# Filling the constant-one key rows of the attention stacks: from Pool memsets to DMA copies of a small ones tile

A Trainium2 kernel in raw Bass, reviewed for correctness before it was run.

## The reference

~~~python
import numpy as np
import jax
import jax.numpy as jnp
def _softmax(x, axis=-1):
    return jax.nn.softmax(x, axis=axis)
def _gelu(x):
    return jax.nn.gelu(x, approximate=True)
def _silu(x):
    return jax.nn.silu(x)
def _sigmoid(x):
    return jax.nn.sigmoid(x)
def _layernorm(x, axis=-1, eps=1e-05):
    m = jnp.mean(x, axis=axis, keepdims=True)
    v = jnp.var(x, axis=axis, keepdims=True)
    return (x - m) / jnp.sqrt(v + eps)
def _scatter_add(tgt, idx, src, axis=0):
    return tgt.at[idx].add(src)
def _segment_sum(src, seg, n):
    return jax.ops.segment_sum(src, seg, n)
kernel_name = 'mk_macaron_d1_jaxref_r4_edfe48'
def setup_inputs(seed: int=0):
    np.random.seed(seed)
    _w = jnp.asarray
    def _L0_attn_setup():
        import jax, jax.numpy as jnp
        import numpy as np
        B, T, D = (2, 512, 256)
        H = 16
        HD = D // H
        WINDOW = 128
        N_GLOBAL = 1
        SCALE = 1.0 / np.sqrt(HD)
        def _attend_mask(T):
            idx = jnp.arange(T)
            dist = jnp.abs(idx[:, None] - idx[None, :])
            attend = dist <= WINDOW
            glb = idx < N_GLOBAL
            attend = attend | glb[:, None] | glb[None, :]
            return attend
        key = jax.random.key(seed)
        ks = jax.random.split(key, 5)
        scale_w = 1.0 / np.sqrt(D)
        return {'x': jax.random.normal(ks[0], (B, T, D), dtype=jnp.float32), 'Wq': jax.random.normal(ks[1], (D, D), dtype=jnp.float32) * scale_w, 'Wk': jax.random.normal(ks[2], (D, D), dtype=jnp.float32) * scale_w, 'Wv': jax.random.normal(ks[3], (D, D), dtype=jnp.float32) * scale_w, 'Wo': jax.random.normal(ks[4], (D, D), dtype=jnp.float32) * scale_w}
    _L0_attn_in = _L0_attn_setup()
    def _L0_ffn_setup():
        import jax, jax.numpy as jnp
        import numpy as np
        CAPACITY_FACTOR = 1.25
        key = jax.random.key(seed)
        ks = jax.random.split(key, 6)
        B, S, H, E = (4, 1024, 256, 8)
        scale = 1.0 / np.sqrt(H)
        return {'tokens': jax.random.normal(ks[0], (B, S, H), dtype=jnp.float32), 'gate_w': jax.random.normal(ks[1], (E, H), dtype=jnp.float32) * scale, 'w1': jax.random.normal(ks[2], (E, H, H), dtype=jnp.float32) * scale, 'b1': jax.random.normal(ks[3], (E, H), dtype=jnp.float32) * 0.01, 'w2': jax.random.normal(ks[4], (E, H, H), dtype=jnp.float32) * scale, 'b2': jax.random.normal(ks[5], (E, H), dtype=jnp.float32) * 0.01}
    _L0_ffn_in = _L0_ffn_setup()
    _d = {'L0_attn_x': _L0_attn_in['x'], 'L0_attn_Wq': _L0_attn_in['Wq'], 'L0_attn_Wk': _L0_attn_in['Wk'], 'L0_attn_Wv': _L0_attn_in['Wv'], 'L0_attn_Wo': _L0_attn_in['Wo'], 'L0_ffn_gate_w': _L0_ffn_in['gate_w'], 'L0_ffn_w1': _L0_ffn_in['w1'], 'L0_ffn_b1': _L0_ffn_in['b1'], 'L0_ffn_w2': _L0_ffn_in['w2'], 'L0_ffn_b2': _L0_ffn_in['b2']}
    _x0 = _d['L0_attn_x']
    _d['L0_attn_x'] = jax.random.normal(jax.random.fold_in(jax.random.key(seed), 1), (4, 2048, 256), dtype=_x0.dtype)
    del _x0
    return _d
def reference(L0_attn_x, L0_attn_Wq, L0_attn_Wk, L0_attn_Wv, L0_attn_Wo, L0_ffn_gate_w, L0_ffn_w1, L0_ffn_b1, L0_ffn_w2, L0_ffn_b2):
    def _L0_attn_ref(x, Wq, Wk, Wv, Wo):
        import jax, jax.numpy as jnp
        import numpy as np
        B, T, D = (2, 512, 256)
        H = 16
        HD = D // H
        WINDOW = 128
        N_GLOBAL = 1
        SCALE = 1.0 / np.sqrt(HD)
        def _attend_mask(T):
            idx = jnp.arange(T)
            dist = jnp.abs(idx[:, None] - idx[None, :])
            attend = dist <= WINDOW
            glb = idx < N_GLOBAL
            attend = attend | glb[:, None] | glb[None, :]
            return attend
        Bb, Tt, Dd = x.shape
        q = (x @ Wq.T).reshape(Bb, Tt, H, HD).transpose(0, 2, 1, 3)
        k = (x @ Wk.T).reshape(Bb, Tt, H, HD).transpose(0, 2, 1, 3)
        v = (x @ Wv.T).reshape(Bb, Tt, H, HD).transpose(0, 2, 1, 3)
        attend = _attend_mask(Tt)
        logits = jnp.einsum('bhqd,bhkd->bhqk', q, k) * SCALE
        logits = jnp.where(attend[None, None, :, :], logits, -jnp.inf)
        weights = jax.nn.softmax(logits, axis=-1)
        weights = jnp.nan_to_num(weights)
        out = jnp.einsum('bhqk,bhkd->bhqd', weights, v)
        out = out.transpose(0, 2, 1, 3).reshape(Bb, Tt, Dd)
        return out @ Wo.T
    def _L0_ffn_ref(tokens, gate_w, w1, b1, w2, b2):
        import jax, jax.numpy as jnp
        import numpy as np
        CAPACITY_FACTOR = 1.25
        B, S, H = tokens.shape
        E = gate_w.shape[0]
        N = B * S
        cap = int(CAPACITY_FACTOR * N / E)
        x = tokens.reshape(N, H)
        probs = jax.nn.softmax(x @ gate_w.T, axis=-1)
        top2_w, top2_idx = jax.lax.top_k(probs, 2)
        a_e = top2_idx.reshape(-1)
        a_w = top2_w.reshape(-1)
        tok_id = jnp.arange(2 * N) // 2
        counts = jnp.bincount(a_e, length=E)
        keep = counts <= cap
        valid = keep[a_e]
        onehot = jax.nn.one_hot(a_e, E, dtype=jnp.int32)
        pos = jnp.take_along_axis(jnp.cumsum(onehot, axis=0) - 1, a_e[:, None], axis=1)[:, 0]
        p = jnp.where(valid, jnp.minimum(pos, cap - 1), cap)
        x_a = x[tok_id]
        buf = jnp.zeros((E, cap + 1, H), dtype=x.dtype).at[a_e, p].set(x_a)
        h = jax.nn.silu(jnp.einsum('ech,efh->ecf', buf, w1) + b1[:, None, :])
        y = jnp.einsum('ecf,egf->ecg', h, w2) + b2[:, None, :]
        contrib = y[a_e, p] * (a_w * valid.astype(x.dtype))[:, None]
        out = contrib.reshape(N, 2, H).sum(axis=1)
        return out.reshape(B, S, H)
    x = L0_attn_x
    x = x + 0.5 * _L0_ffn_ref(_layernorm(x, axis=-1), L0_ffn_gate_w, L0_ffn_w1, L0_ffn_b1, L0_ffn_w2, L0_ffn_b2)
    x = x + _L0_attn_ref(_layernorm(x, axis=-1), L0_attn_Wq, L0_attn_Wk, L0_attn_Wv, L0_attn_Wo)
    x = x + 0.5 * _L0_ffn_ref(_layernorm(x, axis=-1), L0_ffn_gate_w, L0_ffn_w1, L0_ffn_b1, L0_ffn_w2, L0_ffn_b2)
    return x
_drawn_inputs = setup_inputs
def setup_inputs(seed=0):
    import zlib
    import numpy as np
    out = dict(_drawn_inputs(seed))
    spreads = {}
    factors = {}
    for name, (base, spread) in spreads.items():
        noise = np.random.default_rng([zlib.crc32(name.encode()), seed]).standard_normal(out[name].shape)
        drawn = base * np.exp(spread * noise) if base else spread * noise
        out[name] = jnp.asarray(drawn.astype(out[name].dtype))
    for name, factor in factors.items():
        out[name] = (out[name] * factor).astype(out[name].dtype)
    return out
~~~

## The kernel before

This version failed with a data race:

~~~text
RaceCondition: Serialization hazard (Pool instruction with Q7 core 6 writing SBUF partitions 96-111 then Pool instruction with Q7 core 0 writing SBUF partitions 96-111): the earlier instruction is Pool instruction #35 and engine Pool is only synchronized with Pool instructions through #34 when the current instruction issues; two Q7 cores both reading, or both writing, the same 16 SBUF partitions at the same time can corrupt data and hang the Pool engine (seen on trn2 hardware). Make the Pool engine wait for the earlier instruction's completion before it issues the current one.
Earlier instruction:
I-23350 :  PL TensorTensor wait:S[piece2_ready]>=5 out=[dt.bfloat16@pieces0_set+1024:[[1536, 128], [1, 512]]] in=[dt.float32@rest_set:[[512, 128], [1, 512]], dt.bfloat16@pieces0_set+512:[[1536, 128], [1, 512]]] op=AluOpType.subtract  update:S[piece3_ready]++1
Current instruction:
I-23351 :  PL Memset out=[dt.bfloat16@k_stack0_set+884736:[[9216, 3], [1, 2304]]] mode=Const constant=16256  update:S[k_ones]++1
~~~

Parts that the change does not touch are left out, as marked.

~~~python
import concourse.bass as bass
from concourse import mybir
from contextlib import ExitStack
FP32 = mybir.dt.float32
BF16 = mybir.dt.bfloat16
I32 = mybir.dt.int32
ALU = mybir.AluOpType
ACT = mybir.ActivationFunctionType
AX = mybir.AxisListType
B, T, D = 4, 2048, 256
H, HD = 16, 16
E = 8
N = B * T
CAPACITY = int(1.25 * N / E)
EPS = 1e-5
LOGIT_SCALE = 0.25
WINDOW = 128
P = 128
NT = T // P
KC = D // P
HG = 4
NG = H // HG
SP = 32
VW = HD + 1
WIN = 2 * WINDOW + SP
TERMS = 6
KROWS = HD * TERMS
SROWS = KROWS + 3
MASKED = -1.0e30
C_IDENT = 0
C_BAND = C_IDENT + P
C_PICK = C_BAND + 3 * WIN
C_DIAG = C_PICK + NG * SP
C_RANK = C_DIAG + H * VW
C_LOWEST = C_RANK + E
C_END = C_LOWEST + 1
def build(nc, x, wqk, wback, wv, wo, gate, w1, b1, w2, b2, consts, x1, out):
    ctx = ExitStack()
    with ctx:
        def sb(name, shape, dt=FP32):
            return ctx.enter_context(nc.sbuf_tensor(name, shape, dt))
        q_stack = [sb(f"q_stack{i}", [P, HG, T], BF16) for i in range(2)]
        k_stack = [sb(f"k_stack{i}", [P, HG, T + 2 * WINDOW], BF16) for i in range(2)]
        xnT = sb("xnT", [P, KC, T])
        v_sb = sb("v_sb", [P, NT, (H + 1) * VW])
# ... lines 46 to 50 left out
        gate_sum = sb("gate_sum", [P, E])
        std_first = sb("std_first", [P, 2, NT])
        neg_mean = sb("neg_mean", [P, 2, NT])
        mean_move = sb("mean_move", [P, 4])
        late_move = sb("late_move", [P, 4, E])
        attnT = sb("attnT", [P, 2, KC, 2 * P])
        pieces = [sb(f"pieces{i}", [P, 3, 512], BF16) for i in range(2)]
        rest = sb("rest", [P, 512])
        wqk_sb = sb("wqk_sb", [P, NG, KC, P])
        wback_sb = sb("wback_sb", [P, NG, D])
        wv_sb = sb("wv_sb", [P, KC, D + HD])
        wo_sb = sb("wo_sb", [P, KC, D + E])
        gate_sb = sb("gate_sb", [P, KC, E])
        con = sb("con", [P, C_END])
        ones = sb("ones", [P, P])
        neg_half = sb("neg_half", [P, 4])
        v0_all = sb("v0_all", [P, H * VW])
        o_raw = sb("o_raw", [P, 4 * P])
        glob_term = sb("glob_term", [P, 4, HG, VW])
        recip = sb("recip", [P, 4, HG])
        s0T = sb("s0T", [P, NT, H])
        row_max = sb("row_max", [P, 2, HG, NT])
        p0_arg = sb("p0_arg", [P, NT, HG])
        p0 = sb("p0", [P, 2, NT, HG])
        neg_max = [sb(f"neg_max{i}", [NT * HG, P], BF16) for i in range(3)]
        all_logits = sb("all_logits", [P, 2 * B * NT, E])
        logits = [all_logits[:, i * B * NT:(i + 1) * B * NT, :] for i in range(2)]
        stats = sb("stats", [P, 4, 6])
        mean_var = sb("mean_var", [P, 2, 4, 2])
        var_eps = sb("var_eps", [P, 4])
        rstd = sb("rstd", [P, 2, 4])
# ... lines 82 to 97 left out
        masked_o0 = arena[:, 0:H * VW]
        o0_row = arena[0:1, 512:512 + H * VW]
        strip_rows = attnT[:, 0, :, :].rearrange("p k n -> p (k n)")
        wts = rest[:, :].rearrange("p (t e) -> p t e", e=E)
        ident = con[:, C_IDENT:C_IDENT + P]
        take = ident.rearrange("p (h c) -> p h c", c=SP)[:, :, 0:VW]
        band = [con[:, C_BAND + i * WIN:C_BAND + (i + 1) * WIN] for i in range(3)]
        pick = con[:, C_PICK:C_PICK + NG * SP].rearrange("p (g c) -> p g c", g=NG)
        diag = con[:, C_DIAG:C_DIAG + H * VW]
        rank = con[:, C_RANK:C_RANK + E]
        v_heads = v_sb[:, :, :].rearrange("p t (h c) -> p t h c", c=VW)
        v_gates = v_sb[:, :, H * VW:H * VW + E]
        banks = [ctx.enter_context(nc.psum_tensor(f"bank{i}", [P, 512], FP32)) for i in range(8)]
        a_ring, b_ring, o_bank, misc = banks[0:3], banks[3:5], banks[5], banks[6:8]
        names = ["setup_in", "ident_in", "wqk_in", "pick_in", "ones_ready", "wo_in", "half_ready", "x_first0", "x_first1", "x_first2", "x_first3", "x_ring0", "x_ring1", "x_ring2",
                 "wqk_ready", "pads_ready", "k_ones", "v_pads", "wback_in",
                 "stats_ready", "moments_ready", "eps_added", "rstd_ready", "shift_ready", "xn_ready",
                 "base_ready", "logits_in", "move_ready", "moved", "fold_ready",
                 "misc_full0", "misc_full1", "misc_free0", "misc_free1",
                 "peak_ready", "peak0_ready", "sg_ready", "pg_ready", "pg_pads",
                 "row_copied", "row_recip", "row_ready", "first_row", "s0_ready",
                 "piece1_ready", "piece2_ready", "piece3_ready", "rest_ready", "stack0", "stack1", "stack2", "stack3",
                 "a_full", "a_free", "key0_ready", "max_piece", "max_rest", "max_stacked", "p0_diff",
                 "p0_arg_ready", "p0_ready", "b_full", "exp_ready", "band_ready", "pv_done", "o_copied",
                 "glob_ready", "o_added", "recip_ready", "stored", "stored0", "stored1", "stored2",
                 "route_step", "route_exp", "counted", "compared", "found",
                 "pe_step", "dve_step", "act_step", "pool_step"]
        sems = {n: ctx.enter_context(nc.semaphore(n)) for n in names}
        nums = [s.num for s in sems.values()]
        assert max(nums) - min(nums) + 1 == len(nums)
        S = sems
        def reset():
            nc.all_engine_barrier(sems_to_clear=range(min(nums), max(nums) + 1))
        def route(logits, flags):
            L = B * NT
# ... lines 133 to 136 left out
            def wide(r):
                return r.unsqueeze(2).to_broadcast([P, L, E])
            rank_all = rank.unsqueeze(1).to_broadcast([P, L, E])
            with nc.Block() as block:
                @block.vector
                def _(dve):
# ... lines 143 to 171 left out
                    step(dve.scalar_tensor_tensor(out=wts[:, :, :], in0=tmp[3], scalar=0.5,
                                                  in1=keep[:, 0:E].unsqueeze(1).to_broadcast([P, L, E]),
                                                  op0=ALU.mult, op1=ALU.mult))
                @block.scalar
# ... lines 176 to 293 left out
        LAG_B, LAG_PV = NT + 4, NT + 7
        LAG_TURN = LAG_PV + 4
        STACK_DMAS = 2 * TERMS
        MAX_STACKED = 16 * 3
        WARM = 36
        BUSY_XT = ((0, 4), (0, 5), (0, 8), (0, 3))
        BUSY_QK = (3, 4, 0, 0)
        BUSY_A = ((0, 0, 0, 1),)
        Q_TERMS = (0, 0, 1, 1, 0, 2)
        K_TERMS = (0, 1, 1, 0, 2, 0)
        def band_count(n):
            g, j = divmod(n, NT)
            return g * (2 * NT - 2) + min(1 + 2 * j, 2 * NT - 2)
        def pv_count(n, part):
            g, i = divmod(n, NT)
            return g * (3 * NT - 2) + min(3 * i + part, 3 * NT - 2)
        def window(j):
            return (P if j == 0 else 0), (2 * P if j == NT - 1 else 3 * P)
        QK_AT = (-43, -28, -10, 5, 25, 43, 52, 68, 83, 102, 117, 133, 149, 165, 178, 198)
        QK_APART = (2, 2, 2, 2, 2, 2, 1, 3, 1, 1, 1, 1, 1, 1, 2, 2)
        STACK_LAG = 22
        FILLING = 7
        LEFT_AT = {'COPY': 0, 'REST': 1, 'PIECE2': 4, 'PIECE3': 5}
        VALUES_AT = (36, 47, 56, 61, 70, 80, 88, 93)
        VALUES_APART = (2, 1, 1, 2, 2, 1, 1, 0)
        VALUES_AT_OPENING = (36, 47, 56, 61, 71, 80, 88, 94)
        VALUES_APART_OPENING = (1, 1, 1, 2, 2, 1, 1, 0)
        LOGITS_LAG = -2
        FIRST_AT = (-18, -3, 15, 33, 54, 63, 96, 111, 130)
        FIRST_AT_OPENING = (17, 22, 32, 44, 54, 55, 102, 112, 133)
        FIRST_APART = (1, 2, 1, 0, 0, 0, 0, 1, 0)
        EARLY_AT = (-79, -64, -49, -31)
        EARLY = {'LOAD': -20, 'MOMENTS': (1, 3, 5, 7), 'RSTD': 7, 'NORM': (12, 14, 16, 18), 'XT': 19}
        EARLY_AT_OPENING = (-62, -52, -44, -35)
        XT_AT_OPENING = (-40, -31, -24, 6)
        QK_AT_OPENING = (-38, -30, 1, 14, 25, 39, 52, 68, 84, 101, 123, 133, 153, 161, 178, 198)
        OPENING = {'ORDER_HEADS': -55, 'WBACK': -52, 'FOLD': 174, 'K_ONES': 45,
                   'FILL': 20, 'QK_APART': 1, 'STACK': 4, 'STACKS': 12}
        LATE_AT = (99, 115, 131, 146)
        LATE_AT_END = (51, 66, 83, 100)
        LATE = {'LOAD': -6, 'TURN_ATTN': 1, 'PROJECT': ((7, 8, 10, 10), (12, 12, 14, 14)),
                'BASE': 0, 'MOMENTS': (12, 17, 19, 21), 'RSTD': 23, 'STORE': 19}
        OUT_AT = (0, 0, 3, 3, 0, -1, -1, 0, 2, -1, 1, 0, 0, 0, 3, 4)
        OUT = {'TURN': 0, 'ADD': 0, 'RECIP': 1, 'MULT': 1}
        MAX_AT = {'KEY0': -1, 'TURN_MAX': 1, 'MAX': 2, 'PIECES': 3, 'P0': -1, 'EXP0': 6}
        def stages(nb, first):
# ... lines 340 to 342 left out
            def begin(quarter, *event):
                begins.setdefault(quarter, []).append(event)
            def end(quarter, *event):
                ends.setdefault(quarter, []).append(event)
            BATCH, GROUP = 4 * NT * NG, 4 * NT
# ... lines 348 to 355 left out
            for i, (phase, b, c, at) in enumerate(order):
                plan = EARLY if phase == "EARLY" else LATE
                end(at + plan["LOAD"] if b or phase == "LATE" else -96, "LOAD", i)
                if phase == "LATE":
                    for p in range(2):
                        begin(at + LATE["TURN_ATTN"], "TURN_ATTN", i, p)
                        opening(at + LATE["TURN_ATTN"] + 1, "TURN_ATTN_IN", i, p)
                        for part, quarter in enumerate(LATE["PROJECT"][p]):
                            t, k = divmod(part, KC)
                            begin(at + quarter, "PROJECT", i, 2 * p + t, k)
                            if k == KC - 1:
                                opening(at + quarter + 1, "PROJECT_IN", i, 2 * p + t)
                    end(at + LATE["BASE"], "BASE", i)
                    end(at + LATE["STORE"], "STORE", i)
                for t in range(4):
                    quarter = plan["MOMENTS"][t]
                    if (phase, b, c) == ("LATE", nb - 1, 3):
                        quarter = LATE["PROJECT"][t // 2][KC * (t % 2) + KC - 1] + 1
                    end(at + quarter, "MOMENTS", i, t)
                end(at + plan["RSTD"], "RSTD", i)
                if phase == "EARLY":
                    for t in range(4):
# ... lines 378 to 382 left out
            for n in range(NG * nb):
                b, g = divmod(n, NG)
                for c in range(4):
                    at, apart = BATCH * b + QK_AT[4 * g + c], QK_APART[4 * g + c]
                    if b == 0:
                        at = QK_AT_OPENING[4 * g + c]
                        apart = apart if n else OPENING["QK_APART"]
                    for part in range(4):
                        begin(at + apart * part, "QK", n, c, part)
                    done = at + 3 * apart + 1
                    opening(done, "PIECE1", n, c)
                    if first and 2 <= 4 * n + c < FILLING:
                        opening(done + LEFT_AT["COPY"], "QK_COPY", n, c)
                        end(done + LEFT_AT["REST"], "REST_LEFT", n, c)
                        opening(done + LEFT_AT["PIECE2"], "PIECE2", n, c)
                        end(done + LEFT_AT["PIECE3"], "PIECE3", n, c)
                    else:
                        end(done, "REST", n, c)
                        opening(done + 2, "PIECE2", n, c)
                        end(done + 2, "PIECE3", n, c)
                    end(GROUP * n + 16 * c - 44 + STACK_LAG + 1 if b else
                        done + OPENING["STACKS" if n else "STACK"], "STACK", n, c)
                at = GROUP * (n + 1)
                end(at + MAX_AT["KEY0"], "KEY0", n)
                begin(at + MAX_AT["TURN_MAX"], "TURN_MAX", n)
                opening(at + MAX_AT["MAX"], "MAX", n)
# ... lines 409 to 411 left out
                for q in range(4):
                    at = 4 * LAG_TURN + GROUP * n + 16 * q + OUT_AT[4 * g + q]
                    begin(at + OUT["TURN"], "TURN", 4 * n + q)
                    end(at + OUT["ADD"], "OUT_ADD", 4 * n + q)
                    end(at + OUT["RECIP"], "OUT_RECIP", 4 * n + q)
                    end(at + OUT["MULT"], "OUT_MULT", 4 * n + q)
            for b in range(nb):
                for u in range(NT // 2):
                    at, apart = (BATCH * b + VALUES_AT[u], VALUES_APART[u]) if b else \
                        (VALUES_AT_OPENING[u], VALUES_APART_OPENING[u])
                    for part in range(4):
                        t, k = divmod(part, KC)
                        quarter = at + (apart * part if apart else t)
                        begin(quarter, "VALUES", b, 2 * u + t, k)
                        if k == KC - 1:
                            opening(quarter + 1, "VALUES_IN", b, 2 * u + t)
                    if u % 2:
                        end(quarter + LOGITS_LAG, "LOGITS", b, u // 2)
                end(BATCH * b - 40 if b else OPENING["WBACK"], "WBACK", b)
                for stage, at in enumerate(FIRST_AT if b else FIRST_AT_OPENING):
                    at += BATCH * b
                    for part in range(FIRST_PARTS[stage]):
                        begin(at + int(FIRST_APART[stage] * part), "FIRST", b, stage, part)
                    at += int(FIRST_APART[stage] * (FIRST_PARTS[stage] - 1)) + 1
                    opening(at, "FIRST_OUT" if stage == 2 else "FIRST_IN", b, stage)
                    if stage == 2:
                        end(at, "FIRST_IN", b, stage)
            end(OPENING["FILL"], "FILL")
            if first:
                end(OPENING["ORDER_HEADS"], "ORDER_HEADS")
                for i in range(2 * HG):
                    end(OPENING["K_ONES"] + 8 * i, "K_ONES", *divmod(i, HG))
                for half in range(2):
                    begin(OPENING["FOLD"] + 16 * half, "FOLD", half)
                    opening(OPENING["FOLD"] + 16 * half + 1, "FOLD_IN", half)
                at = BATCH * nb + 7
                for op in range(ROUTE_OPS):
                    end(at + 4 * op, "ROUTE", op)
                end(max(at + 4 * ROUTE_OPS, BATCH * nb + 4 * LAG_B) + 4, "COUNT")
            return order, opens, begins, ends
        ROUTE_OPS = 19
        ROUTED = B * NT + (B - 1) * NT
        FIRST_PARTS = (4, 4, 4, 1, 1, 1, 1, 4, 1)
        FILLS = ("XT", "TURN_ATTN", "PROJECT", "QK", "TURN_MAX", "TURN", "VALUES", "FIRST", "FOLD")
        PARTED = ("PROJECT", "QK", "VALUES", "FIRST")
        EMPTIED = {"XT_IN": "XT", "TURN_ATTN_IN": "TURN_ATTN", "PROJECT_IN": "PROJECT", "REST": "QK", "QK_COPY": "QK", "PIECES": "TURN_MAX",
                   "OUT_MULT": "TURN", "VALUES_IN": "VALUES", "FIRST_IN": "FIRST", "FOLD_IN": "FOLD"}
        def schedule(nb, first):
# ... lines 460 to 463 left out
            for k in steps:
# ... lines 465 to 477 left out
                if 0 <= b < items:
                    events.append(("CUT", b))
                q, turn = divmod(k + 3 - LAG_TURN, 4)
                if turn == 0 and 0 <= q < items // 4:
                    events.append(("GLOB", q))
# ... lines 483 to 499 left out
        def attend(nb, dram, batch_at, tiles_at, first):
# ... lines 501 to 558 left out
            def stack_sem(x):
                return S[f"stack{x % 4}"]
            def stacked(x):
                return 16 * STACK_DMAS * (x // 4 + 1)
            with nc.Block() as block:
                @block.sync
                def _(sp):
# ... lines 566 to 582 left out
                    for kind, *n in events:
# ... lines 584 to 597 left out
                        elif kind == "WBACK":
# ... lines 599 to 601 left out
                            for half in range(2):
                                sp.dma_start(wback_sb[64 * half:64 * (half + 1), :, :].rearrange("p g d -> p (g d)"),
                                             wback[64 * half:64 * (half + 1), :, :]
                                             .rearrange("(h d) g n -> d h (g n)", h=HG)).then_inc(S["wback_in"], 16)
                        elif kind == "STACK":
                            g, c = n
# ... lines 608 to 610 left out
                            cols = slice(512 * c, 512 * (c + 1))
                            k_cols = slice(WINDOW + 512 * c, WINDOW + 512 * (c + 1))
                            for piece, ready in enumerate(("piece1_ready", "piece2_ready", "piece3_ready")):
                                sp.wait_ge(S[ready], i + 1)
                                for t in range(TERMS):
                                    at = slice(HD * t, HD * (t + 1))
                                    if Q_TERMS[t] == piece:
                                        sp.dma_start(q_stack[g % 2][at, :, cols], pieces[i % 2][0:64, piece, :])\
                                          .then_inc(stack_sem(i), 16)
                                    if K_TERMS[t] == piece and not (first and g == 0 and t):
                                        sp.dma_start(k_stack[g % 2][at, :, k_cols], pieces[i % 2][64:128, piece, :])\
                                          .then_inc(stack_sem(i), 16)
                        elif kind == "MAX":
                            g, = n
                            sp.wait_ge(*emptied("TURN_MAX", g))
                            for i in range(3):
                                sp.dma_start(q_stack[g % 2][KROWS + i:KROWS + i + 1, :, :], neg_max[i][:, :])\
                                  .then_inc(S["max_stacked"], 16)
                        elif kind == "STORE":
                            i, = n
                            for t in range(4):
                                sp.wait_ge(*emptied("PROJECT", i, t))
                            sp.dma_start(rows(out, i), x_tiles(i)).then_inc(store_of[i][0], 16)
                    for m in range(3):
                        laps = [lap for s, lap in store_of.values() if s is S[f"stored{m}"]]
                        if laps:
                            sp.wait_ge(S[f"stored{m}"], max(laps))
                @block.tensor
                def _(pe):
                    def keep_busy(count):
                        for _ in range(count):
                            pe.matmul(o_bank[:, 0:P], ones[:, :], ones[:, :], start=True, stop=True)
                    if first:
                        pe.wait_ge(S["ones_ready"], 1)
                        keep_busy(WARM)
                        pe.wait_ge(S["ident_in"], 16)
                    for kind, *n in events:
# ... lines 648 to 707 left out
                        elif kind == "QK":
                            g, c, part = n
                            half, k = divmod(part, KC)
                            if part == 0:
                                if g == 0 and first:
                                    keep_busy(BUSY_QK[c])
                                if g == 0 and c == 0 and first:
                                    pe.wait_ge(S["wqk_ready"], 1)
                                pe.wait_ge(*emptied("XT", early_index[g // NG, c], 1))
                                claim(pe, "QK", g, c)
# ... lines 718 to 739 left out
                        elif kind == "FIRST":
# ... lines 741 to 752 left out
                            elif stage == 1:
                                if part == 0:
                                    pe.wait_ge(*emptied("FIRST", b, 0))
                                    pe.wait_ge(S["wback_in"], 32 * (b + 1))
                                    claim(pe, "FIRST", b, stage)
                                k, half = divmod(part, 2)
                                for g in range(2 * half, 2 * half + 2):
                                    for s in range(4):
# ... lines 761 to 764 left out
                            elif stage == 2:
                                half, k = divmod(part, KC)
                                if part == 0:
                                    pe.wait_ge(*emptied("FIRST", b, 1))
# ... lines 769 to 790 left out
                            elif stage == 6:
                                pe.wait_ge(*emptied("VALUES", b, 0))
                                pe.wait_ge(S["v_pads"], 1)
                                claim(pe, "FIRST", b, stage)
                                last = pe.matmul(m[:, 0:H * VW], ones[0:1, :], v_sb[0:1, 0, 0:H * VW],
# ... lines 796 to 813 left out
                        elif kind == "A":
                            n, h = n
                            g, t = divmod(n, NT)
                            if first and n < len(BUSY_A):
                                keep_busy(BUSY_A[n][h])
                            if first and n == 0 and h == 0:
                                pe.wait_ge(S["pads_ready"], 1)
                            if h == 0 and t in (0, 3, 7, 11):
                                i = 4 * g + (t + 1) // 4
# ... lines 823 to 826 left out
                            for s in range(4):
                                q = P * t + SP * s
                                last = pe.matmul(a_ring[i % len(a_ring)][SP * s:SP * (s + 1), 0:WIN],
                                                 q_stack[g % 2][0:KROWS, h, q:q + SP],
                                                 k_stack[g % 2][0:KROWS, h, q:q + WIN],
                                                 start=True, stop=True)
                            last.then_inc(S["a_full"], 1)
                        elif kind == "TURN_MAX":
                            g, = n
                            pe.wait_ge(S["key0_ready"], g + 1)
                            claim(pe, "TURN_MAX", g)
                            for s in range(NT * HG // SP):
                                last = pe.matmul(
                                    bank_of("TURN_MAX", g)[SP * s:SP * (s + 1), 0:P],
                                    row_max[:, g % 2, 2 * s:2 * s + 2, :].rearrange("p h t -> p (h t)"), ident,
                                    start=True, stop=True)
                            last.then_inc(full_sem("TURN_MAX", g), 1)
                        elif kind == "B":
                            n, h = n
                            g, j = divmod(n, NT)
                            c0, c1 = window(j)
                            if j == 0 and h == 0:
                                pe.wait_ge(S["max_stacked"], MAX_STACKED * (g + 1))
                                if first and g < 2:
                                    pe.wait_ge(S["k_ones"], HG * (g + 1))
                            i = HG * n + h
                            if i >= len(b_ring):
                                pe.wait_ge(S["exp_ready"], i - len(b_ring) + 1)
                            for s in range(4):
                                start, final = max(c0, SP * s), min(c1, SP * s + WIN)
                                last = pe.matmul(
                                    b_ring[i % len(b_ring)][SP * s:SP * (s + 1), start:final],
                                    k_stack[g % 2][0:SROWS, h, WINDOW + P * j + SP * s:WINDOW + P * j + SP * (s + 1)],
                                    q_stack[g % 2][0:SROWS, h, P * (j - 1) + start:P * (j - 1) + final],
                                    start=True, stop=True)
                            last.then_inc(S["b_full"], 1)
                        elif kind == "PV":
                            n, part = n
                            g, i = divmod(n, NT)
                            j = i - 1 + part
                            if g % NG == 0 and part == 2 or n % (NG * NT) == 0 and part == 1:
# ... lines 868 to 899 left out
                def _(act):
                    if first:
                        act.wait_ge(S["half_ready"], 1)
                        act.activation(warm[:, :], neg_half[:, 0:1], ACT.Identity)
                        act.wait_ge(S["pads_ready"], 1)
                    for kind, *n in events:
                        if kind == "NORM" and not on_vector(n[0]):
# ... lines 907 to 955 left out
                        elif kind == "STACK" and n[0] == 0 and first:
                            _, c = n
                            k_cols = slice(WINDOW + 512 * c, WINDOW + 512 * (c + 1))
                            for piece, ready in enumerate(("piece1_ready", "piece2_ready", "piece3_ready")):
                                act.wait_ge(S[ready], c + 1)
                                for t in range(1, TERMS):
                                    if K_TERMS[t] == piece:
                                        act.dma_start(k_stack[0][HD * t:HD * (t + 1), :, k_cols],
                                                      pieces[c % 2][64:128, piece, :]).then_inc(stack_sem(c), 16)
                        elif kind == "PIECE2":
# ... lines 966 to 1011 left out
                        elif kind == "B":
                            n, h = n
                            g, j = divmod(n, NT)
                            c0, c1 = window(j)
                            if n >= 4 and h == 0:
# ... lines 1017 to 1032 left out
                def _(pool):
                    for kind, *n in events:
                        if kind == "RSTD":
# ... lines 1036 to 1059 left out
                            else:
                                late = i - early_count[i]
                                pool.tensor_tensor(mean_move[:, :], mean_var[:, i % 2, :, 0], neg_mean[:, b % 2, tiles],
                                                   ALU.add).then_inc(S["move_ready"], 1)
                                pool.wait_ge(S["move_ready"], i + 1)
                                pool.tensor_tensor(late_move[:, :, :],
                                                   mean_move[:, :].unsqueeze(2).to_broadcast([P, 4, E]),
                                                   gate_sum[:, :].unsqueeze(1).to_broadcast([P, 4, E]), ALU.mult)\
                                    .then_inc(S["moved"], 1)
                                pool.wait_ge(S["moved"], 2 * late + 1)
                                pool.tensor_tensor(late_move[:, :, :], gates(i), late_move[:, :, :],
                                                   ALU.subtract).then_inc(S["moved"], 1)
                                pool.wait_ge(S["moved"], 2 * late + 2)
                                pool.wait_ge(S["rstd_ready"], i + 1)
                                pool.tensor_tensor(logits[1][:, tiles_at(b, c), :], late_move[:, :, :],
                                                   rstd[:, i % 2, :].unsqueeze(2).to_broadcast([P, 4, E]), ALU.mult)\
                                    .then_inc(S["shift_ready"], 1)
                        elif kind == "K_ONES":
                            stack, h = n
                            pool.memset(k_stack[stack][KROWS:SROWS, h, :], 1.0).then_inc(S["k_ones"], 1)
                        elif kind == "FILL":
                            pool.memset(v_heads[:, :, 0:H, HD], 1.0).then_inc(S["v_pads"], 1)
                        elif kind == "LOGITS":
                            b, c = n
                            pool.wait_ge(*emptied("VALUES", b, 4 * c + 3))
                            pool.tensor_copy(logits[0][:, tiles_at(b, c), :], v_gates[:, 4 * c:4 * c + 4, :])\
                                .then_inc(S["logits_in"], 1)
                        elif kind == "BASE":
                            i, = n
                            _, b, c, _ = order[i]
                            pool.wait_ge(S["logits_in"], 4 * b + c + 1)
                            pool.wait_ge(S["shift_ready"], early_index[b, c] + 1)
                            late = i - early_count[i]
                            if late == 0 and first:
                                pool.wait_ge(S["fold_ready"], 1)
                            if ring.index(i) >= 3:
                                pool.wait_ge(S["shift_ready"], ring[ring.index(i) - 3] + 1)
                            pool.tensor_tensor(gates(i), logits[0][:, tiles_at(b, c), :],
                                               std_first[:, b % 2, 4 * c:4 * c + 4].unsqueeze(2).to_broadcast([P, 4, E]),
                                               ALU.mult).then_inc(S["base_ready"], 1)
                        elif kind == "P0":
# ... lines 1101 to 1129 left out
                        elif kind == "CUT":
                            n, = n
                            g, j = divmod(n, NT)
                            pool.wait_ge(S["exp_ready"], HG * (n + 1))
                            if j > 0:
# ... lines 1135 to 1143 left out
                        elif kind == "GLOB":
                            n, = n
                            g, quartet = divmod(n, 4)
                            pool.wait_ge(S["p0_ready"], g + 1)
                            if g % NG == 0 and quartet == 0:
# ... lines 1149 to 1151 left out
                            at = VW * HG * (g % NG)
                            pool.tensor_tensor(
                                glob_term[:, :, :, :],
                                v0_all[:, at:at + VW * HG]
                                .rearrange("p (o h c) -> p o h c", o=1, c=VW).to_broadcast([P, 4, HG, VW]),
                                p0[:, g % 2, 4 * quartet:4 * quartet + 4, :].unsqueeze(3)
                                .to_broadcast([P, 4, HG, VW]), ALU.mult).then_inc(S["glob_ready"], 1)
                @block.vector
                def _(dve):
                    if first:
                        dve.memset(ones[:, :], 1.0).then_inc(S["ones_ready"], 1)
                        dve.memset(neg_half[:, :], -0.5).then_inc(S["half_ready"], 1)
                        for m in b_ring:
                            dve.memset(m[:, :], 0.0)
                        dve.memset(wv_sb[:, :, D + E:], 0.0)
                        for s in range(2):
                            dve.memset(k_stack[s][0:KROWS, :, 0:WINDOW], 0.0)
                            last = dve.memset(k_stack[s][0:KROWS, :, WINDOW + T:], 0.0)
                        last.then_inc(S["pads_ready"], 1)
                    for kind, *n in events:
                        if kind == "MOMENTS":
                            i, t = n
                            phase, b, c, _ = order[i]
                            if t == 0 and phase == "EARLY":
                                dve.wait_ge(*x_loaded(i))
                            if t == 0 and i >= 2:
                                dve.wait_ge(S["shift_ready"], i - 1)
                            if phase == "LATE":
                                dve.wait_ge(*emptied("PROJECT", i, t))
                            if 4 * i + t >= 4:
                                dve.wait_ge(S["moments_ready"], 4 * i + t - 3)
# ... lines 1183 to 1194 left out
                        elif kind == "ROUTE":
                            op, = n
                            values, wide, rows = route_view()
                            spread = [r.unsqueeze(2).to_broadcast([P, ROUTED, E]) for r in rows]
                            ranks = rank.unsqueeze(1).to_broadcast([P, ROUTED, E])
                            if op:
                                dve.wait_ge(S["route_step"], op)
# ... lines 1202 to 1243 left out
                        elif kind == "ORDER_HEADS":
                            dve.wait_ge(S["wqk_in"], 16)
                            dve.tensor_copy(
                                wqk_sb[:, :, :, :].rearrange("p g k (x d h) -> p (g k x) d h", x=2, h=HG),
                                wqk_raw.rearrange("p (x h d) -> p x d h", h=HG, d=HD)).then_inc(S["wqk_ready"], 1)
                        elif kind == "PROJECT_IN":
                            i, t = n
# ... lines 1251 to 1277 left out
                        elif kind == "FIRST_IN":
# ... lines 1279 to 1285 left out
                            if stage == 0:
                                if first and b == 0:
                                    dve.wait_ge(S["pick_in"], 32)
                                dve.tensor_tensor(first_scaled[:, :, :], pick,
                                                  m[:, 0:NG].unsqueeze(2).to_broadcast([P, NG, SP]), ALU.mult)\
                                   .then_inc(done, 1)
                            elif stage == 1:
# ... lines 1293 to 1310 left out
                            elif stage == 5:
                                dve.wait_ge(*emptied("FIRST", b, 3))
                                dve.tensor_tensor(sg_arg, sg_arg, m[:, 0:H].unsqueeze(1).to_broadcast([P, NT, H]),
                                                  ALU.subtract).then_inc(done, 1)
                            elif stage == 6:
# ... lines 1316 to 1453 left out
def kernel(**inputs):
# ... lines 1455 to 1474 left out
    for name, array in laid.items():
        arrays[f"in_{name}"] = np.ascontiguousarray(array)
        args[name] = nc.dram_tensor(f"in_{name}", array.shape, FP32, kind="ExternalInput").ap()
    x1 = nc.dram_tensor("x1_scratch", (B, T, D), FP32, kind="Internal").ap()
    out = nc.dram_tensor("out_x", (B, T, D), FP32, kind="ExternalOutput").ap()
# ... lines 1480 to 1483 left out
~~~

## The change

The three rows of `k_stack` that multiply the stacked negative row maxima must hold 1.0 before the first masked-logit matmuls. This version has VectorE fill a small bf16 tile, `key_ones`, once at the start. The sync queue then copies that tile, broadcast along the free dimension, into rows 96 to 98 of each stack with one DMA per stack. Pool therefore no longer issues an instruction that starts at partition 96, and each stack gets its own completion semaphore for TensorE to wait on.

~~~diff
--- before.py
+++ after.py
@@ -62,8 +62,9 @@
         wo_sb = sb("wo_sb", [P, KC, D + E])
         gate_sb = sb("gate_sb", [P, KC, E])
         con = sb("con", [P, C_END])
         ones = sb("ones", [P, P])
+        key_ones = sb("key_ones", [P, 512], BF16)
         neg_half = sb("neg_half", [P, 4])
         v0_all = sb("v0_all", [P, H * VW])
         o_raw = sb("o_raw", [P, 4 * P])
         glob_term = sb("glob_term", [P, 4, HG, VW])
@@ -109,9 +110,9 @@
         v_gates = v_sb[:, :, H * VW:H * VW + E]
         banks = [ctx.enter_context(nc.psum_tensor(f"bank{i}", [P, 512], FP32)) for i in range(8)]
         a_ring, b_ring, o_bank, misc = banks[0:3], banks[3:5], banks[5], banks[6:8]
         names = ["setup_in", "ident_in", "wqk_in", "pick_in", "ones_ready", "wo_in", "half_ready", "x_first0", "x_first1", "x_first2", "x_first3", "x_ring0", "x_ring1", "x_ring2",
-                 "wqk_ready", "pads_ready", "k_ones", "v_pads", "wback_in",
+                 "wqk_ready", "pads_ready", "k_ones0", "k_ones1", "key_ones_ready", "v_pads", "wback_in",
                  "stats_ready", "moments_ready", "eps_added", "rstd_ready", "shift_ready", "xn_ready",
                  "base_ready", "logits_in", "move_ready", "moved", "fold_ready",
                  "misc_full0", "misc_full1", "misc_free0", "misc_free1",
                  "peak_ready", "peak0_ready", "sg_ready", "pg_ready", "pg_pads",
@@ -438,10 +439,10 @@
                         end(at, "FIRST_IN", b, stage)
             end(OPENING["FILL"], "FILL")
             if first:
                 end(OPENING["ORDER_HEADS"], "ORDER_HEADS")
-                for i in range(2 * HG):
-                    end(OPENING["K_ONES"] + 8 * i, "K_ONES", *divmod(i, HG))
+                for i in range(2):
+                    end(OPENING["K_ONES"] + 32 * i, "K_ONES", i)
                 for half in range(2):
                     begin(OPENING["FOLD"] + 16 * half, "FOLD", half)
                     opening(OPENING["FOLD"] + 16 * half + 1, "FOLD_IN", half)
                 at = BATCH * nb + 7
@@ -625,8 +626,15 @@
                             sp.wait_ge(*emptied("TURN_MAX", g))
                             for i in range(3):
                                 sp.dma_start(q_stack[g % 2][KROWS + i:KROWS + i + 1, :, :], neg_max[i][:, :])\
                                   .then_inc(S["max_stacked"], 16)
+                        elif kind == "K_ONES":
+                            stack, = n
+                            sp.wait_ge(S["key_ones_ready"], 1)
+                            rows_of = k_stack[stack][KROWS:SROWS, :, :].rearrange("p h n -> p (h n)").rearrange("p (a b) -> p a b", b=512)
+                            sp.dma_start(rows_of, key_ones[KROWS:SROWS, :].unsqueeze(1)
+                                         .to_broadcast([SROWS - KROWS, HG * (T + 2 * WINDOW) // 512, 512]))\
+                              .then_inc(S[f"k_ones{stack}"], 16)
                         elif kind == "STORE":
                             i, = n
                             for t in range(4):
                                 sp.wait_ge(*emptied("PROJECT", i, t))
@@ -847,9 +855,9 @@
                             c0, c1 = window(j)
                             if j == 0 and h == 0:
                                 pe.wait_ge(S["max_stacked"], MAX_STACKED * (g + 1))
                                 if first and g < 2:
-                                    pe.wait_ge(S["k_ones"], HG * (g + 1))
+                                    pe.wait_ge(S[f"k_ones{g}"], 16)
                             i = HG * n + h
                             if i >= len(b_ring):
                                 pe.wait_ge(S["exp_ready"], i - len(b_ring) + 1)
                             for s in range(4):
@@ -1073,11 +1081,8 @@
                                 pool.wait_ge(S["rstd_ready"], i + 1)
                                 pool.tensor_tensor(logits[1][:, tiles_at(b, c), :], late_move[:, :, :],
                                                    rstd[:, i % 2, :].unsqueeze(2).to_broadcast([P, 4, E]), ALU.mult)\
                                     .then_inc(S["shift_ready"], 1)
-                        elif kind == "K_ONES":
-                            stack, h = n
-                            pool.memset(k_stack[stack][KROWS:SROWS, h, :], 1.0).then_inc(S["k_ones"], 1)
                         elif kind == "FILL":
                             pool.memset(v_heads[:, :, 0:H, HD], 1.0).then_inc(S["v_pads"], 1)
                         elif kind == "LOGITS":
                             b, c = n
@@ -1163,8 +1168,9 @@
                         dve.memset(neg_half[:, :], -0.5).then_inc(S["half_ready"], 1)
                         for m in b_ring:
                             dve.memset(m[:, :], 0.0)
                         dve.memset(wv_sb[:, :, D + E:], 0.0)
+                        dve.memset(key_ones[:, :], 1.0).then_inc(S["key_ones_ready"], 1)
                         for s in range(2):
                             dve.memset(k_stack[s][0:KROWS, :, 0:WINDOW], 0.0)
                             last = dve.memset(k_stack[s][0:KROWS, :, WINDOW + T:], 0.0)
                         last.then_inc(S["pads_ready"], 1)
~~~

## The check

The check is the build for the chip, then a run in the instruction-level simulator with its race detector on. The run must end, and the outputs must be finite and agree with the reference within bounds. The ways it can end:

A. it passes
B. a data race: two accesses to the same memory (SBUF, PSUM or DRAM) that nothing orders, a PSUM bank conflict among them
C. a semaphore race: a wait that different increments can meet, or an increment or clear that is not ordered with a wait and can change what the wait sees
D. deadlock or hang: instructions wait on each other for ever, whether the build finds the cycle, the simulator stops, or the run times out
E. NaN or inf turns up in an output or on the way
F. wrong values: finite, but they differ from the reference by more than the check allows
G. a read of memory that was never written or still holds another tile's data, or an access out of bounds
H. the build refuses the kernel: no space, an operand or instruction that the hardware rules do not allow, or a check of the builder such as low-precision accumulation
I. the chip stops the program with an error

## The review, before the run

**The earlier hazard.** The report pairs a full-height Pool op, where core 6 writes partitions 96-111, with a Pool memset starting at partition 96, where core 0 serves the same partitions. The only Pool instruction shown with a non-zero start partition was `pool.memset(k_stack[stack][KROWS:SROWS, h, :], 1.0)`, and it is gone. The Pool ops still visible (`mean_move`, `late_move`, `gates(i)`, `glob_term`, `v_heads`, `logits`) start at partition 0, where each core serves its own 16 partitions. This matches what the Trainium skill's "GPSIMD Engine Reference" says of core ownership. The Pool lines left out cannot be checked. The detector had stopped at Pool instruction 36, so later Pool code was not proven by that run.

**`key_ones`.** It has one writer, `dve.memset(key_ones[:, :], 1.0).then_inc(S["key_ones_ready"], 1)`, and two readers, the two DMAs. Each follows `sp.wait_ge(S["key_ones_ready"], 1)`. The tile is never rewritten in that block. The memset covers all 128 partitions, so rows 96 to 98 are initialised.

**`k_stack` rows 96-98.** `KROWS` = 16 × 6 = 96 and `SROWS` = 99. The DMA is the only writer shown. The stacking DMAs write `at = slice(HD * t, HD * (t + 1))`, which ends at row 96, and the pad memsets cover `0:KROWS`. Both are disjoint from the new writes. "A" matmuls read `0:KROWS` only. "B" matmuls read `0:SROWS`, after `pe.wait_ge(S[f"k_ones{g}"], 16)` at `j == 0 and h == 0` for `g < 2`. Later groups reuse rows that nobody rewrites.

**Counts.** `k_ones0` and `k_ones1` each receive one DMA of 16 and are awaited at 16. Separate semaphores mean the second DMA's partial increments cannot satisfy the wait for the first. `key_ones_ready` receives 1 and is awaited at 1. All three are in `names`, so `reset()` clears them after their increments have been observed. The list grows to about 84 semaphores.

**Shapes.** One partition row of the stack holds 4 × (2048 + 256) = 9216 elements, which is 18 × 512. The destination becomes [3, 18, 512] by merging contiguous dims and splitting again. The source is [3, 1, 512] broadcast to [3, 18, 512]. Partitions stay in dim 0 on both sides, and the innermost run is 1024 contiguous bytes. Only the source repeats elements. Both sides are bf16, so no cast is asked of the hardware queue.

**Order and deadlock.** The events are now `("K_ONES", i)` for i = 0 and 1 at quarters 45 and 77, and the handler unpacks `stack, = n`. The first "B" is at about 4 × `LAG_B` = 80 quarters, and group 1's first "B" is 64 quarters later, at 144. Sync therefore reaches each DMA before the matching TensorE wait in the common event list. Its only new wait is on an opening memset with no dependence on Sync. No cycle appears.

**Passes other than the first.** The event is emitted and awaited only under `first`. Later passes keep the rows, as the old version did.

**Numerics.** The same bf16 1.0 reaches the same elements, including the pad columns that the memset used to cover.

**Space.** `key_ones` adds 1 KiB per partition. The visible large tensors sum to about 145 KiB. The x ring, exp tiles and arena are in omitted lines. The usable limit is near 208 KiB, and aliases such as `wts = rest[...]` show that space was managed carefully. A refusal is possible but not indicated.

**Names.** `rows_of` and `stack` become locals of the sync function. A clash with an omitted line could, and a leftover use of `S["k_ones"]` would, fail the build. Nothing visible suggests either.

**Least trusted place.** The omitted Pool code after the opening, such as P0 and CUT, deserves the least trust. The stricter Pool check has not been shown to pass there.

Chances: A 77%, B 9%, C 2%, D 2%, E 1%, F 2%, G 1%, H 5%, I 1%.

Forecast: A

## The result

The version passed the check. It also gave the right result on a Trainium2 chip.

## Why

The earlier run decides what had to change. Pool instruction #35 was a `subtract` over 128 partitions. The memset after it started at 884736 = 96 × 9216 elements, which is partition 96. The message gives partitions 96-111 to core 6 in the first instruction and to core 0 in the second, so Pool's cores split an instruction from its own start partition. The new version removes the memset from Pool and issues a Sync DMA instead. That hazard cannot recur at this place, because the Pool instruction that started at partition 96 is gone; the two instructions wrote different tensors, and it was the start partition that put core 0 on partitions 96-111.

**Source tile.** `dve.memset(key_ones[:, :], 1.0).then_inc(S["key_ones_ready"], 1)` is the only write shown. The Sync queue runs `sp.wait_ge(S["key_ones_ready"], 1)` before each DMA. It is the one wait shown that names the memset directly; whether Sync's earlier waits on later work would also have ordered the read was not tested.

**Destination rows.** `KROWS` is 16 × 6 = 96 and `SROWS` is 99. The stacking DMAs end at row 96, the pad memsets cover `0:KROWS`, and "A" matmuls read `0:KROWS`. Among the accesses shown, the new DMA therefore overlaps only the "B" matmuls' `0:SROWS` reads. Those follow `pe.wait_ge(S[f"k_ones{g}"], 16)`, placed at `j == 0 and h == 0`, before the group's first read. The three rows times 9216 elements are covered exactly, since 9216 = 18 × 512. A destination one 512-element block short would have left columns of the last head that "B" reads and no line shown writes.

**Semaphore counts.** Each of `k_ones0` and `k_ones1` receives one increment of 16 and is awaited at 16. The two names matter. "DMA: Bandwidth & Descriptors" in the Trainium skill says that a hardware-generated DMA uses the largest engine count up to 16 that divides both slowest dimensions. It adds that the unused share of the 16 is posted at once. Here both slowest dimensions are 3, so by that rule three engines carry data and 13 counts arrive early.

Had both DMAs shared one semaphore, two early shares would make 26. A first wait at 16 would then not show by itself that any row had landed. The second DMA is scheduled at quarter 77 and group 0's first "B" near 80, so the second could be in flight. That slip was not run.

**Order of events.** The DMAs stand at quarters 45 and 77, the first "B" matmuls of groups 0 and 1 near 80 and 144. Sync reaches each DMA before the matching TensorE wait in the event list. Its new wait depends only on an opening VectorE memset, so no cycle forms there.

**Alternatives.** Keeping the memset on Pool would have needed a wait, such as one on `piece3_ready`, or an explicit drain before it. By the same rule, the next Pool instruction to write partitions 96-111 through core 6 would have needed a wait that covers the memset or an explicit drain. Neither was run.

**What the evidence does not settle.** The pass shows that the Pool instructions after that point raise no report, but the Pool lines printed do not show which wait orders each one. The later passes rely on rows 96-98 staying untouched. The lines printed never rewrite them, but the omitted lines were not read. The SBUF total is known only to have been accepted.

## On a chip

The version was also right on a trn2 chip, so a simulator pass left no visible gap here. In general it may leave open how DMA completion counts arrive relative to the data, since the chip posts unused engines' counts early; that rests on the Trainium skill's "DMA: Bandwidth & Descriptors", and nothing shown says whether the simulator models it.

## The review in hindsight

The forecast was right. The deciding step was checking that the only shown Pool instruction with a non-zero start partition "is gone", and then tracing the replacement DMA's source, rows and waits with numbers. The remark that separate semaphores keep "the second DMA's partial increments" from meeting the first wait was also correct. It could have been sharpened by counting 13 early increments for a DMA over three partitions.

The review applied the skill's core ownership to instructions that start at partition 0, where it fits. Taken as a rule for every instruction, a fixed ownership of 16 partitions per core would give partitions 96-111 to core 6 both times and would not explain the hazard. The tool message itself shows core 0 serving them, so the split follows each instruction's start partition.

## What to carry to other kernels

When the work moves to a DMA, recheck the source's ready semaphore, the exact rows and columns covered, and the reader's wait for the full 16. Where a wait must single out one of several DMAs in flight, give that DMA its own semaphore, because on a hardware queue a DMA that uses few engines posts most of its 16 counts before its data lands.
